# A change to a kernel

A Trainium2 kernel in Tile for eight cores. Each change is traced through the code before it is run; then its result is given, and at the end why.

## The reference

~~~python
import numpy as np
import jax
import jax.numpy as jnp
def _softmax(x, axis=-1):
    return jax.nn.softmax(x, axis=axis)
def _gelu(x):
    return jax.nn.gelu(x, approximate=True)
def _silu(x):
    return jax.nn.silu(x)
def _sigmoid(x):
    return jax.nn.sigmoid(x)
def _layernorm(x, axis=-1, eps=1e-5):
    m = jnp.mean(x, axis=axis, keepdims=True)
    v = jnp.var(x, axis=axis, keepdims=True)
    return (x - m) / jnp.sqrt(v + eps)
def _scatter_add(tgt, idx, src, axis=0):
    return tgt.at[idx].add(src)
def _segment_sum(src, seg, n):
    return jax.ops.segment_sum(src, seg, n)
kernel_name = 'mk_adj_resnorm_d2_adj_512_022de6'
def setup_float32(seed: int = 0):
    np.random.seed(seed)
    _w = jnp.asarray
    def _rec_inputs():
        import jax
        import jax.numpy as jnp
        _gk = jax.random.key(0)
        x = -0.0002928 + 1 * jax.random.normal(jax.random.fold_in(_gk, 1), (32, 512, 512), jnp.float32)
        _w = (1.0 + jnp.arange(512, dtype=jnp.float32)) ** -0.5
        _w = _w / _w.mean()
        _pij = jnp.clip(0.03125 * _w[:, None] * _w[None, :], 0.0, 1.0)
        _a = jax.random.uniform(jax.random.fold_in(_gk, 2), (512, 512)) < _pij
        _a = jnp.logical_or(_a, jnp.eye(512, dtype=bool))
        _af = _a.astype(jnp.float32)
        adj = _af
        return x, adj
    x, adj = _rec_inputs()
    def _L0_gnn_setup():
        import jax, jax.numpy as jnp
        import numpy as np
        B, N, D = (4, 2048, 512)
        H, HD = (8, 64)
        key = jax.random.key(0)
        ks = jax.random.split(key, 6)
        x = jax.random.normal(ks[0], (B, N, D), dtype=jnp.float32)
        adj = (jax.random.uniform(ks[1], (N, N)) < 0.1).astype(jnp.float32)
        adj = jnp.maximum(adj, jnp.eye(N, dtype=jnp.float32))
        s = 0.02
        Wq = jax.random.normal(ks[2], (D, H * HD), dtype=jnp.float32) * s
        Wk = jax.random.normal(ks[3], (D, H * HD), dtype=jnp.float32) * s
        Wv = jax.random.normal(ks[4], (D, H * HD), dtype=jnp.float32) * s
        bq = jnp.zeros((H * HD,), dtype=jnp.float32)
        bk = jnp.zeros((H * HD,), dtype=jnp.float32)
        bv = jnp.zeros((H * HD,), dtype=jnp.float32)
        return {'x': x, 'adj': adj, 'Wq': Wq, 'bq': bq, 'Wk': Wk, 'bk': bk, 'Wv': Wv, 'bv': bv}
    _L0_gnn_all = _L0_gnn_setup()
    _L0_gnn_in = {k: v for k, v in _L0_gnn_all.items() if k in ('Wq', 'bq', 'Wk', 'bk', 'Wv', 'bv', )}
    del _L0_gnn_all
    def _L1_gnn_setup():
        import jax, jax.numpy as jnp
        import numpy as np
        B, N, F_IN, F_OUT = (16, 2048, 512, 512)
        key = jax.random.key(0)
        k1, k2, k3 = jax.random.split(key, 3)
        x = jax.random.normal(k1, (B, N, F_IN), dtype=jnp.float32)
        adj = jax.random.uniform(k2, (N, N), dtype=jnp.float32)
        bound = np.sqrt(6.0 / F_OUT)
        weight = jax.random.uniform(k3, (F_IN, F_OUT), dtype=jnp.float32, minval=-bound, maxval=bound)
        bias = jnp.zeros((F_OUT,), dtype=jnp.float32)
        return {'x': x, 'adj': adj, 'weight': weight, 'bias': bias}
    _L1_gnn_all = _L1_gnn_setup()
    _L1_gnn_in = {k: v for k, v in _L1_gnn_all.items() if k in ('weight', 'bias', )}
    del _L1_gnn_all
    return {
        "x": x,
        "adj": adj,
        "L0_gnn_Wq": _L0_gnn_in["Wq"],
        "L0_gnn_bq": _L0_gnn_in["bq"],
        "L0_gnn_Wk": _L0_gnn_in["Wk"],
        "L0_gnn_bk": _L0_gnn_in["bk"],
        "L0_gnn_Wv": _L0_gnn_in["Wv"],
        "L0_gnn_bv": _L0_gnn_in["bv"],
        "L1_gnn_weight": _L1_gnn_in["weight"],
        "L1_gnn_bias": _L1_gnn_in["bias"],
    }
def reference_float32(x, adj, L0_gnn_Wq, L0_gnn_bq, L0_gnn_Wk, L0_gnn_bk, L0_gnn_Wv, L0_gnn_bv, L1_gnn_weight, L1_gnn_bias):
    import jax
    import jax.numpy as jnp
    def _L0_gnn_ref(x, adj, Wq, bq, Wk, bk, Wv, bv):
        import jax, jax.numpy as jnp
        import numpy as np
        B, N, D = (4, 2048, 512)
        H, HD = (8, 64)
        b, n, _ = x.shape
        q = (x @ Wq + bq).reshape(b, n, H, HD)
        k = (x @ Wk + bk).reshape(b, n, H, HD)
        v = (x @ Wv + bv).reshape(b, n, H, HD)
        scores = jnp.einsum('bihd,bjhd->bhij', q, k) / jnp.sqrt(jnp.float32(HD))
        mask = jnp.where(adj == 0, jnp.float32(-1000000000.0), jnp.float32(0.0))
        scores = scores + mask[None, None, :, :]
        weights = jax.nn.softmax(scores, axis=-1)
        out = jnp.einsum('bhij,bjhd->bihd', weights, v)
        return out.reshape(b, n, H * HD)
    def _L1_gnn_ref(x, adj, weight, bias):
        import jax, jax.numpy as jnp
        import numpy as np
        B, N, F_IN, F_OUT = (16, 2048, 512, 512)
        deg = adj.sum(axis=1)
        deg_inv_sqrt = jnp.where(deg > 0, jax.lax.rsqrt(deg), 0.0)
        norm_adj = adj * deg_inv_sqrt[:, None] * deg_inv_sqrt[None, :]
        support = jnp.einsum('bni,io->bno', x, weight)
        output = jnp.einsum('nm,bmo->bno', norm_adj, support)
        return output + bias
    x = _layernorm(x + _L0_gnn_ref(x, adj, L0_gnn_Wq, L0_gnn_bq, L0_gnn_Wk, L0_gnn_bk, L0_gnn_Wv, L0_gnn_bv), axis=-1)
    x = _layernorm(x + _L1_gnn_ref(x, adj, L1_gnn_weight, L1_gnn_bias), axis=-1)
    return x
def setup_inputs():
    return {k: jnp.asarray(v).astype(jnp.bfloat16) for k, v in setup_float32(0).items()}
def reference(**inputs):
    out = reference_float32(**{k: v.astype(jnp.float32) for k, v in inputs.items()})
    return jax.tree.map(lambda v: v.astype(jnp.bfloat16), out)
~~~

## The kernel

This version passes the check below.

~~~python
import concourse.bass as bass
import concourse.tile as tile
from concourse import mybir
from concourse.libnrt import get_dma_mask_from_physical, logical_to_physical_core_id, PhysicalAddress
from concourse.kernels.custom_comms.mesh import tile_mesh_allgather_device
from concourse.masks import make_identity
BF = mybir.dt.bfloat16
F32 = mybir.dt.float32
ALU = mybir.AluOpType
ACTF = mybir.ActivationFunctionType
ET = mybir.EngineType
NB = 4
NT = 4
NC = 4
H = 8
HD = 64
POOL_MASKS = (0, 2, 4, 10, 13)
POOL_MASKS_LAST = (0, 2, 4, 9, 11, 13)
RZ_LO, RZ_HI = 1e-15, 1e12
def input_shard_spec():
    return {"x": (("core_a", "core_b", "hbm"), None, None)}
def rank0_route(arm):
    lead = arm.logical - arm.logical % 8
    phys = logical_to_physical_core_id(lead, arm.node_id_4)
    pa = PhysicalAddress.from_phys(phys, node_id=arm.node_id_4)
    return phys, pa
def kernel(tc, ins, outs):
    nc = tc.nc
    out = outs[0]
    x, adj = ins["x"], ins["adj"]
    groups = [list(range(8))]
    from contextlib import ExitStack
    with ExitStack() as st:
        const = st.enter_context(tc.sbuf_pool(name="const", bufs=1))
        io = st.enter_context(tc.sbuf_pool(name="io", bufs=2))
        work = st.enter_context(tc.sbuf_pool(name="work", bufs=2))
        pp = st.enter_context(tc.sbuf_pool(name="pp", bufs=6))
        fbp = st.enter_context(tc.sbuf_pool(name="fbp", bufs=2))
        small = st.enter_context(tc.sbuf_pool(name="small", bufs=8))
        ps_s = st.enter_context(tc.psum_pool(name="ps_s", bufs=2))
        ps_o = st.enter_context(tc.psum_pool(name="ps_o", bufs=2))
        ps_p = st.enter_context(tc.psum_pool(name="ps_p", bufs=2))
        dram = st.enter_context(tc.tile_pool(name="dram", bufs=1, space=bass.MemoryType.DRAM))
        xs = [const.tile([128, NT, 512], BF, name=f"x{b}") for b in range(NB)]
        def xr(b):
            return x[b].rearrange("(p t) c -> p t c", t=NT)
        wt = {n: const.tile([128, NC, 512], BF, name=n) for n in
              ("L0_gnn_Wq", "L0_gnn_Wk", "L0_gnn_Wv", "L1_gnn_weight")}
        def load_w(name, eng):
            eng.dma_start(out=wt[name][:], in_=ins[name].rearrange("(k p) o -> p k o", p=128))
        adj_sb = const.tile([128, NT, 512], BF, name="adj_sb")
        bqk = const.tile([128, 2, NC], BF, name="bqk")
        bqk_f = const.tile([128, 2, NC], F32, name="bqk_f")
        bv_b = const.tile([128, 512], BF, name="bv_b")
        bg_b = const.tile([128, 512], BF, name="bg_b")
        ident = const.tile([128, 128], BF, name="ident")
        warm = const.tile([128, 512], BF, name="warm")
        mhalf = const.tile([128, NT], F32, name="mhalf")
        maskT = const.tile([128, NT, 512], BF, name="maskT")
        anT = const.tile([128, NT, 512], BF, name="anT")
        deg = const.tile([128, NT], F32, name="deg")
        dinv = const.tile([128, NT], F32, name="dinv")
        dpos = const.tile([128, NT], F32, name="dpos")
        diag = const.tile([128, NT, 128], BF, name="diag")
        rz_all = const.tile([128, NB, 4, 2, 4], F32, name="rz_all")
        actw = const.tile([128, 1], F32, name="actw")
        eps = const.tile([128, 1], F32, name="eps")
        vs = []
        for i in range(2):
            v = const.tile([128, NT, H, HD + 1], BF, name=f"v{i}")
            vs.append(v)
        okc = const.tile([128, 128], F32, name="okc")
        flag = const.tile([128, 2], F32, name="flag")
        flag_all = const.tile([128, 8, 2], F32, name="flag_all")
        cnt = const.tile([128, 1], F32, name="cnt")
        flag_sum = const.tile([128, 1], F32, name="flag_sum")
        ones = const.tile([128, 1], F32, name="ones")
        bad_i = const.tile([1, 1], mybir.dt.int32, name="bad_i")
        recv = [dram.tile([8, 128, NT * 512], BF, name=f"recv{b}") for b in range(2)]
        chunks = [(2, 0, 2), (2, 2, 4)] + [(3, t, t + 1) for t in range(NT)]
        recv_l = [const.tile([128, 7, (hi - lo) * 512], BF, name=f"recv_l{b}_{lo}") for b, lo, hi in chunks]
        fb_in = dram.tile([128, NB * NT * 512], BF, name="fb_in")
        fb_out = dram.tile([8, 128, NB * NT * 512], BF, name="fb_out")
        man = tc.manual_schedule(engines={ET.PE, ET.Activation, ET.DVE, ET.Pool, ET.SP})
        man.__enter__()
        nc.vector.memset(warm[:], 0.0)
        nc.vector.memset(mhalf[:], -0.5)
        nc.vector.memset(actw[:], 1.0)
        nc.vector.memset(eps[:], 1e-5)
        nc.vector.memset(ones[:], 1.0)
        nc.sync.dma_start(out=xs[0][:, 0:2, :], in_=xr(0)[:, 0:2, :])
        nc.scalar.dma_start(out=xs[0][:, 2:4, :], in_=xr(0)[:, 2:4, :])
        def load_w_cols(name, eng, lo, hi):
            eng.dma_start(out=wt[name][:, :, lo:hi], in_=ins[name].rearrange("(k p) o -> p k o", p=128)[:, :, lo:hi])
        load_w_cols("L0_gnn_Wq", nc.sync, 0, 256)
        load_w_cols("L0_gnn_Wk", nc.scalar, 0, 256)
        nc.sync.dma_start(out=bqk[:, 0, :], in_=ins["L0_gnn_bq"].rearrange("(k p) -> p k", p=128))
        nc.scalar.dma_start(out=bqk[:, 1, :], in_=ins["L0_gnn_bk"].rearrange("(k p) -> p k", p=128))
        make_identity(nc, ident[:])
        nc.scalar.preload_act_table_set("natural_log_exp_and_others")
        nc.sync.dma_start(out=adj_sb[:], in_=adj.rearrange("(p t) m -> p t m", t=NT))
        load_w("L0_gnn_Wv", nc.sync)
        load_w_cols("L0_gnn_Wq", nc.sync, 256, 512)
        load_w_cols("L0_gnn_Wk", nc.sync, 256, 512)
        nc.sync.dma_start(out=bv_b[:], in_=ins["L0_gnn_bv"][:].partition_broadcast(128))
        for i in range(2):
            nc.gpsimd.memset(vs[i][:, :, :, HD:HD + 1], 1.0)
        nc.sync.dma_start(out=xs[1][:], in_=xr(1))
        nc.sync.dma_start(out=bg_b[:], in_=ins["L1_gnn_bias"][:].partition_broadcast(128))
        load_w("L1_gnn_weight", nc.sync)
        nc.sync.dma_start(out=xs[2][:], in_=xr(2))
        nc.sync.dma_start(out=xs[3][:], in_=xr(3))
        pw = ps_p.tile([128, 512], F32, name="pw", tag="p")
        for i in range(6):
            nc.tensor.matmul(pw[:], warm[:, 0:128], warm[:], start=True, stop=True)
        S = [dict() for _ in range(NB)]
        def adj_deg(t):
            nc.vector.tensor_reduce(out=deg[:, t:t + 1], in_=adj_sb[:, t, :], axis=mybir.AxisListType.X, op=ALU.add)
        def adj_stats():
            nc.vector.tensor_scalar(out=dpos[:], in0=deg[:], scalar1=0.0, scalar2=None, op0=ALU.is_gt)
            nc.vector.tensor_scalar(out=dinv[:], in0=deg[:], scalar1=1e-30, scalar2=None, op0=ALU.max)
            nc.gpsimd.tensor_tensor(out=dinv[:], in0=dinv[:], in1=mhalf[:], op=ALU.pow)
            nc.vector.tensor_tensor(out=dinv[:], in0=dinv[:], in1=dpos[:], op=ALU.mult)
            for t in range(NT):
                nc.gpsimd.tensor_scalar(out=diag[:, t, :], in0=ident[:], scalar1=dinv[:, t:t + 1], scalar2=None, op0=ALU.mult)
        def adj_src(t, m):
            return adj_sb[:, t, :].rearrange("p (q m) -> p m q", m=NT)[:, m, :]
        def mask_unit(m):
            pt = ps_p.tile([128, 512], BF, name="ptT", tag="p")
            for t in range(NT):
                nc.tensor.transpose(pt[:, t * 128:(t + 1) * 128], adj_src(t, m), ident[:])
            nc.vector.tensor_scalar(out=maskT[:, m, :], in0=pt[:], scalar1=0.0, scalar2=None, op0=ALU.not_equal)
        def an_unit(m):
            pt = ps_p.tile([128, 512], F32, name="ptA", tag="p")
            for t in range(NT):
                nc.tensor.matmul(pt[:, t * 128:(t + 1) * 128], adj_src(t, m), diag[:, t, :], start=True, stop=True)
            nc.vector.tensor_scalar(out=anT[:, m, :], in0=pt[:], scalar1=dinv[:, m:m + 1], scalar2=None, op0=ALU.mult)
        def xT_unit(b, c2):
            d = S[b]
            if c2 == 0:
                d["xT"] = work.tile([128, NC, 512], BF, name="xT")
            pt = ps_p.tile([128, 2, 512], BF, name="ptx", tag="p")
            for t in range(NT):
                for c in range(2):
                    nc.tensor.transpose(pt[:, c, t * 128:(t + 1) * 128], xs[b][:, t, (2 * c2 + c) * 128:(2 * c2 + c + 1) * 128], ident[:])
            if b == 0 and c2 == 0:
                nc.scalar.copy(d["xT"][:, 0:2, :], pt[:])
            else:
                nc.vector.tensor_copy(d["xT"][:, 2 * c2:2 * c2 + 2, :], pt[:])
        def xT_dma(b):
            xT = S[b]["xT"] = work.tile([128, NC, 512], BF, name="xT")
            for t in range(NT):
                nc.sync.dma_start_transpose(out=xT[:, :, t * 128:(t + 1) * 128], in_=xr(b)[:, t, :])
        def qk_unit(b, which, m):
            d = S[b]
            w = wt["L0_gnn_Wq" if which == 0 else "L0_gnn_Wk"]
            if which == 0 and m == 0:
                d["qT"] = work.tile([128, NC, 512], BF, name="qT")
                d["kT"] = work.tile([128, NC, 512], BF, name="kT")
            dst = d["qT" if which == 0 else "kT"]
            pt = ps_p.tile([128, 512], F32, name="ptq", tag="p")
            for c in range(NC):
                nc.tensor.matmul(pt[:], w[:, c, m * 128:(m + 1) * 128], d["xT"][:, c, :], start=(c == 0), stop=(c == NC - 1))
            nc.scalar.activation(dst[:, m, :], pt[:], ACTF.Identity, bias=bqk_f[:, which, m:m + 1])
        def v_unit(b, t):
            d = S[b]
            d["v"] = vs[b % 2]
            pt = ps_p.tile([128, 512], F32, name="ptv", tag="p")
            for c in range(NC):
                nc.tensor.matmul(pt[:], d["xT"][:, c, t * 128:(t + 1) * 128], wt["L0_gnn_Wv"][:, c, :], start=(c == 0), stop=(c == NC - 1))
            nc.vector.tensor_tensor(out=d["v"][:, t, :, 0:HD], in0=pt[:].rearrange("p (h e) -> p h e", h=H),
                                    in1=bv_b[:].rearrange("p (h e) -> p h e", h=H), op=ALU.add)
        def row_stats(mv, src):
            stats = small.tile([128, 6], F32, name="stats")
            nc.vector.bn_stats(out=stats[:], in_=src)
            nc.vector.bn_aggr(out=mv, in_=stats[:])
        def rstd(mv, lo, hi):
            n = hi - lo
            lv = small.tile([128, NT], F32, name="lv")
            rs = small.tile([128, NT], F32, name="rs")
            nc.scalar.activation(lv[:, 0:n], mv[:, lo:hi, 1], ACTF.Ln, bias=eps[:])
            nc.scalar.activation(rs[:, 0:n], lv[:, 0:n], ACTF.Exp, scale=-0.5)
            return rs
        def emit_s(k):
            b, r = divmod(k, 16)
            pair, j = divmod(r, NT)
            d = S[b]
            s = d[("s", r)] = ps_s.tile([128, 2, 512], F32, name="s")
            for hh in range(2):
                lo = hh * 64
                nc.tensor.matmul(s[:, hh, :], d["kT"][lo:lo + 64, pair, j * 128:(j + 1) * 128],
                                 d["qT"][lo:lo + 64, pair, :], start=True, stop=True)
        def emit_exp(k):
            b, r = divmod(k, 16)
            p = S[b][("p", r)] = pp.tile([128, 2, 512], BF, name="p")
            nc.scalar.activation(p[:], S[b].pop(("s", r))[:], ACTF.Exp, scale=0.125)
        def emit_mask(k):
            b, r = divmod(k, 16)
            j = r % NT
            p = S[b][("p", r)]
            eng = nc.gpsimd if r in (POOL_MASKS if b + 1 < NB else POOL_MASKS_LAST) else nc.vector
            eng.tensor_tensor(out=p[:], in0=p[:], in1=maskT[:, j:j + 1, :].to_broadcast([128, 2, 512]), op=ALU.mult)
        def emit_av(k):
            b, r = divmod(k, 16)
            pair, j = divmod(r, NT)
            d = S[b]
            p = d.pop(("p", r))
            if j == 0:
                d["o"] = [ps_o.tile([128, 2, 2, HD + 1], F32, name="o") for _ in range(2)]
            for half in range(2):
                for ib in range(2):
                    i = half * 2 + ib
                    for hh in range(2):
                        nc.tensor.matmul(d["o"][half][:, ib, hh, :], p[:, hh, i * 128:(i + 1) * 128],
                                         d["v"][:, j, 2 * pair + hh, :],
                                         start=(j == 0 and ib == 0 and hh == 0), stop=(j == NT - 1 and ib == 1 and hh == 1))
        def norm(b, pair, half):
            d = S[b]
            if pair == 0 and half == 0:
                d["r"] = work.tile([128, NT, 512], BF, name="r")
                d["st1"] = small.tile([128, NT, 4, 6], F32, name="st1", bufs=2)
            o = d["o"][half]
            rz = rz_all[:, b, pair, half, :].rearrange("p (i h o) -> p i h o", i=2, h=2)
            nc.vector.reciprocal(rz, o[:, :, :, HD:HD + 1])
            dst = d["r"][:, 2 * half:2 * half + 2, pair * 128:(pair + 1) * 128].rearrange("p i (h e) -> p i h e", h=2)
            nc.vector.tensor_tensor(out=dst, in0=o[:, :, :, 0:HD], in1=rz.to_broadcast([128, 2, 2, HD]), op=ALU.mult)
        def ln1_add(b, pair, eng, lo=0, hi=NT):
            r = S[b]["r"][:, lo:hi, pair * 128:(pair + 1) * 128]
            eng.tensor_tensor(out=r, in0=r, in1=xs[b][:, lo:hi, pair * 128:(pair + 1) * 128], op=ALU.add)
        def ln1_stats(b, pair, lo=0, hi=NT):
            d = S[b]
            for t in range(lo, hi):
                nc.vector.bn_stats(out=d["st1"][:, t, pair, :], in_=d["r"][:, t, pair * 128:(pair + 1) * 128])
        def ln1_aggr(b, lo, hi):
            d = S[b]
            if lo == 0:
                d["x1"] = work.tile([128, NT, 512], BF, name="x1", bufs=1)
                d["x1b"] = work.tile([128, NT, 512], BF, name="x1b")
                d["mv1"] = small.tile([128, NT, 2], F32, name="mv1")
            for t in range(lo, hi):
                nc.vector.bn_aggr(out=d["mv1"][:, t, :], in_=d["st1"][:, t, :, :])
            d[("rs1", lo)] = rstd(d["mv1"], lo, hi)
        def ln1_norm(b, lo, hi):
            d = S[b]
            off = lo if ("rs1", lo) in d else 0
            rs = d[("rs1", off)]
            for t in range(lo, hi):
                nc.vector.tensor_scalar(out=d["x1"][:, t, :], in0=d["r"][:, t, :], scalar1=d["mv1"][:, t, 0:1],
                                        scalar2=rs[:, t - off:t - off + 1], op0=ALU.subtract, op1=ALU.mult)
                nc.gpsimd.tensor_tensor(out=d["x1b"][:, t, :], in0=d["x1"][:, t, :], in1=bg_b[:], op=ALU.add)
        def g1(b, k):
            d = S[b]
            if k == 0:
                d["uT"] = work.tile([128, NC, 512], BF, name="uT", bufs=1)
            pt = ps_p.tile([128, 512], F32, name="ptu", tag="p")
            for m in range(NT):
                nc.tensor.matmul(pt[:], d["x1"][:, m, k * 128:(k + 1) * 128], anT[:, m, :], start=(m == 0), stop=(m == NT - 1))
            nc.scalar.copy(d["uT"][:, k, :], pt[:])
        def g2_mm(b, t):
            d = S[b]
            if t == 0:
                d["y"] = io.tile([128, NT, 512], BF, name="yout")
                d["yt"] = work.tile([128, NT, 512], BF, name="yt", bufs=1)
                d["mv2"] = small.tile([128, NT, 2], F32, name="mv2")
            pt = d[("g2", t)] = ps_p.tile([128, 512], F32, name="pty", tag="p")
            for k in range(NC):
                nc.tensor.matmul(pt[:], d["uT"][:, k, t * 128:(t + 1) * 128], wt["L1_gnn_weight"][:, k, :], start=(k == 0), stop=(k == NC - 1))
        def g2_evac(b, t):
            d = S[b]
            y = d["yt"][:, t, :]
            nc.vector.tensor_tensor(out=y, in0=d.pop(("g2", t))[:], in1=d["x1b"][:, t, :], op=ALU.add)
            row_stats(d["mv2"][:, t, :], y)
        def g2_res(b, t):
            d = S[b]
            pt = d[("g2", t)] = ps_p.tile([128, 512], F32, name="pty", tag="p")
            nc.tensor.matmul(pt[:], ident[:], d["x1b"][:, t, :], start=True, stop=False)
            for k in range(NC):
                nc.tensor.matmul(pt[:], d["uT"][:, k, t * 128:(t + 1) * 128], wt["L1_gnn_weight"][:, k, :], start=False, stop=(k == NC - 1))
        def g2_res_stats(b, t):
            d = S[b]
            row_stats(d["mv2"][:, t, :], d[("g2", t)][:])
        def g2_res_norm(b, t):
            d = S[b]
            mv = d["mv2"]
            rs = rstd(mv, t, t + 1)
            nm = small.tile([128, 2], F32, name="nm2")
            nc.scalar.activation(nm[:, 0:1], mv[:, t, 0:1], ACTF.Identity, scale=-1.0)
            nc.scalar.activation(nm[:, 1:2], nm[:, 0:1], ACTF.Identity, scale=rs[:, 0:1])
            nc.scalar.activation(d["y"][:, t, :], d.pop(("g2", t))[:], ACTF.Identity, scale=rs[:, 0:1], bias=nm[:, 1:2])
        def g2(b, t):
            g2_mm(b, t)
            g2_evac(b, t)
        def ln2_rstd(b, lo, hi):
            d = S[b]
            rs = rstd(d["mv2"], lo, hi)
            nm = small.tile([128, NT], F32, name="nm")
            nc.vector.scalar_tensor_tensor(out=nm[:, 0:hi - lo], in0=d["mv2"][:, lo:hi, 0], scalar=-1.0, in1=rs[:, 0:hi - lo],
                                           op0=ALU.mult, op1=ALU.mult)
            d[("rs2", lo)] = (rs, nm)
        def ln2_norm(b, lo, hi, eng=None):
            d = S[b]
            rs, nm = d.pop(("rs2", lo))
            for t in range(lo, hi):
                if eng is None:
                    nc.scalar.activation(d["y"][:, t, :], d["yt"][:, t, :], ACTF.Identity, scale=rs[:, t - lo:t - lo + 1],
                                         bias=nm[:, t - lo:t - lo + 1])
                else:
                    eng.tensor_scalar(out=d["y"][:, t, :], in0=d["yt"][:, t, :], scalar1=d["mv2"][:, t, 0:1],
                                      scalar2=rs[:, t - lo:t - lo + 1], op0=ALU.subtract, op1=ALU.mult)
        def all_inc(arm, phys0):
            return sum(get_dma_mask_from_physical(logical_to_physical_core_id(arm.logical + r, arm.node_id_4), phys0).bit_count()
                       for r in range(1, 8))
        def send(b):
            yf = S[b]["y"][:].rearrange("p t c -> p (t c)")
            for arm in tc.SwitchCoreId([ET.Pool], n=256):
                rank = arm.logical % 8
                phys0, pa0 = rank0_route(arm)
                if rank == 0:
                    if b == 0:
                        cc.wait_entry_barrier(synchronizes=[])
                    cc.wait_inc(cc.sems[b], all_inc(arm, phys0), acquire=[recv[b][:]])
                else:
                    cc.remote_dma(recv[b][rank], yf, remote_sem=cc.sems[b], pid=pa0.pnc, routing_id=pa0.rid,
                                  dma_engine_mask=get_dma_mask_from_physical(int(arm) % 128, phys0))
            for arm in tc.SwitchCoreId([ET.SP], n=256):
                if arm.logical % 8 == 0:
                    nc.sync.dma_start(out=out[b].rearrange("(p t) c -> p (t c)", t=NT), in_=yf)
                    for r in range(1, 8):
                        nc.sync.dma_start(out=out[r * NB + b].rearrange("(p t) c -> p (t c)", t=NT), in_=recv[b][r])
        def send_chunk(b, lo, hi):
            c = chunks.index((b, lo, hi))
            sem = cc.sems[2 + c]
            y = S[b]["y"][:, lo:hi, :].rearrange("p t c -> p (t c)")
            for arm in tc.SwitchCoreId([ET.Pool], n=256):
                rank = arm.logical % 8
                phys0, pa0 = rank0_route(arm)
                if rank == 0:
                    if c == 2:
                        cc.wait_inc(sem, all_inc(arm, phys0) + 16, acquire=[recv_l[c][:], flag_all[:]])
                    else:
                        cc.wait_inc(sem, all_inc(arm, phys0), acquire=[recv_l[c][:]])
                else:
                    cc.remote_dma(recv_l[c][:, rank - 1, :], y, remote_sem=sem, pid=pa0.pnc, routing_id=pa0.rid,
                                  dma_engine_mask=get_dma_mask_from_physical(int(arm) % 128, phys0))
            dst = out.rearrange("(r b) (p t) c -> p r b (t c)", b=NB, t=NT)[:, :, b, lo * 512:hi * 512]
            for arm in tc.SwitchCoreId([ET.SP], n=256):
                if arm.logical % 8 == 0:
                    nc.sync.dma_start(out=dst[:, 0, :], in_=y)
                    nc.sync.dma_start(out=dst[:, 1:8, :], in_=recv_l[c][:])
        def flag_send():
            rz = rz_all[:].rearrange("p b q h x -> p (b q h x)")
            nc.vector.tensor_scalar(out=okc[:], in0=rz, scalar1=RZ_LO, scalar2=RZ_HI, op0=ALU.max, op1=ALU.min)
            nc.vector.tensor_tensor(out=okc[:], in0=okc[:], in1=rz, op=ALU.is_equal)
            nc.vector.tensor_reduce(out=cnt[:], in_=okc[:], axis=mybir.AxisListType.X, op=ALU.add)
            nc.vector.tensor_scalar(out=flag[:], in0=cnt[:].to_broadcast([128, 2]), scalar1=127.5, scalar2=None, op0=ALU.is_lt)
            cc.remote_dma_broadcast_einops(flag_all[:], flag[:], remote_sem=cc.sems[4], repeat="R p f -> S p R f")
        def flag_recv():
            for arm in tc.SwitchCoreId([ET.Pool], n=256):
                if arm.logical % 8 != 0:
                    cc.wait_inc(cc.sems[4], 16, acquire=[flag_all[:]])
            nc.vector.tensor_reduce(out=flag_sum[:], in_=flag_all[:, :, 0], axis=mybir.AxisListType.X, op=ALU.add)
            pt = ps_p.tile([128, 512], F32, name="ptf", tag="p")
            nc.tensor.matmul(pt[0:1, 0:1], flag_sum[:], ones[:], start=True, stop=True)
            nc.vector.tensor_copy(bad_i[:], pt[0:1, 0:1])
        def fallback():
            addm = const.tile([128, NT, 512], F32, name="addm")
            for t in range(NT):
                for m in range(NT):
                    nc.vector.tensor_scalar(out=addm[:, t, m * 128:(m + 1) * 128], in0=adj_src(t, m), scalar1=0.0, scalar2=-1e9,
                                            op0=ALU.is_equal, op1=ALU.mult)
            for b in range(NB):
                d = S[b]
                d.clear()
                for c2 in range(2):
                    xT_unit(b, c2)
                for m in range(NC):
                    qk_unit(b, 0, m)
                    qk_unit(b, 1, m)
                for t in range(NT):
                    v_unit(b, t)
                d["r"] = work.tile([128, NT, 512], BF, name="r")
                d["st1"] = small.tile([128, NT, 4, 6], F32, name="st1", bufs=2)
                for pair in range(4):
                    for t in range(NT):
                        s = ps_s.tile([128, 2, 512], F32, name="s")
                        sm = fbp.tile([128, 2, 512], F32, name="sm")
                        p = pp.tile([128, 2, 512], BF, name="p")
                        mx = small.tile([128, 2], F32, name="mx")
                        for hh in range(2):
                            lo = hh * 64
                            nc.tensor.matmul(s[:, hh, :], d["qT"][lo:lo + 64, pair, t * 128:(t + 1) * 128],
                                             d["kT"][lo:lo + 64, pair, :], start=True, stop=True)
                            nc.vector.scalar_tensor_tensor(out=sm[:, hh, :], in0=s[:, hh, :], scalar=0.125, in1=addm[:, t, :],
                                                           op0=ALU.mult, op1=ALU.add)
                        nc.vector.tensor_reduce(out=mx[:], in_=sm[:], axis=mybir.AxisListType.X, op=ALU.max)
                        nc.vector.tensor_tensor(out=sm[:], in0=sm[:], in1=mx[:].rearrange("p (h o) -> p h o", o=1).to_broadcast([128, 2, 512]),
                                                op=ALU.subtract)
                        nc.scalar.activation(p[:], sm[:], ACTF.Exp)
                        pT = pp.tile([128, 2, 512], BF, name="p")
                        pt = ps_p.tile([128, 2, 512], BF, name="ptx", tag="p")
                        for hh in range(2):
                            for j in range(NT):
                                nc.tensor.transpose(pt[:, hh, j * 128:(j + 1) * 128], p[:, hh, j * 128:(j + 1) * 128], ident[:])
                        nc.vector.tensor_copy(pT[:], pt[:])
                        o = ps_o.tile([128, 2, HD + 1], F32, name="of", tag="o")
                        for hh in range(2):
                            for j in range(NT):
                                nc.tensor.matmul(o[:, hh, :], pT[:, hh, j * 128:(j + 1) * 128], d["v"][:, j, 2 * pair + hh, :],
                                                 start=(j == 0 and hh == 0), stop=(j == NT - 1 and hh == 1))
                        rz = small.tile([128, 2, 1], F32, name="rz")
                        nc.vector.reciprocal(rz[:], o[:, :, HD:HD + 1])
                        nc.vector.tensor_tensor(out=d["r"][:, t, pair * 128:(pair + 1) * 128].rearrange("p (h e) -> p h e", h=2),
                                                in0=o[:, :, 0:HD], in1=rz[:].to_broadcast([128, 2, HD]), op=ALU.mult)
                for pair in range(4):
                    ln1_add(b, pair, nc.vector)
                    ln1_stats(b, pair)
                ln1_aggr(b, 0, NT)
                ln1_norm(b, 0, NT)
                for k in range(NC):
                    g1(b, k)
                for t in range(NT):
                    g2(b, t)
                ln2_rstd(b, 0, NT)
                ln2_norm(b, 0, NT)
                nc.sync.dma_start(out=fb_in[:, b * NT * 512:(b + 1) * NT * 512], in_=d["y"][:].rearrange("p t c -> p (t c)"))
            tile_mesh_allgather_device(tc, fb_out[:], fb_in[:], replica_groups=groups)
            for r in range(8):
                nc.sync.dma_start(out=out[r * NB:(r + 1) * NB].rearrange("b (p t) c -> p b (t c)", t=NT),
                                  in_=fb_out[r].rearrange("p (b f) -> p b f", b=NB))
        LAG = 3
        NS = 16 * NB
        from functools import partial as P
        ext = {}
        def at(slot, f):
            ext.setdefault(slot, []).append(f)
        units = {k: [] for k in range(NS + LAG)}
        def put(b, r, *us):
            units[16 * b + r].extend(us)
        d = S[0]
        d["xT"] = work.tile([128, NC, 512], BF, name="xT")
        pts = [ps_p.tile([128, 2, 512], BF, name="ptx", tag="p") for _ in range(2)]
        for th in range(2):
            for c2 in range(2):
                for c in range(2):
                    for t in (2 * th, 2 * th + 1):
                        nc.tensor.transpose(pts[c2][:, c, t * 128:(t + 1) * 128],
                                            xs[0][:, t, (2 * c2 + c) * 128:(2 * c2 + c + 1) * 128], ident[:])
        nc.vector.tensor_copy(d["xT"][:, 0:2, :], pts[0][:])
        nc.scalar.copy(d["xT"][:, 2:4, :], pts[1][:])
        nc.vector.tensor_copy(bqk_f[:], bqk[:])
        for w in range(2):
            qk_unit(0, w, 0)
        def Q(b, m):
            return P(qk_unit, b, 0, m)
        def K(b, m):
            return P(qk_unit, b, 1, m)
        def V(b, t):
            return P(v_unit, b, t)
        put(0, 0, *[P(mask_unit, m) for m in range(4)], V(0, 0))
        put(0, 1, V(0, 1), Q(0, 1))
        put(0, 2, V(0, 2), K(0, 1))
        put(0, 3, V(0, 3))
        put(0, 4, Q(0, 2))
        put(0, 5, K(0, 2))
        put(0, 6, Q(0, 3))
        put(0, 8, K(0, 3))
        at(0, P(xT_dma, 1))
        at(9, P(xT_dma, 2))
        at(24, P(xT_dma, 3))
        put(0, 10, Q(1, 0))
        put(0, 11, K(1, 0))
        put(0, 12, V(1, 0))
        put(0, 13, V(1, 1))
        put(0, 14, Q(1, 1))
        put(0, 15, K(1, 1))
        for t in range(NT):
            at(5 + 2 * t, P(adj_deg, t))
        at(12, adj_stats)
        G1 = [[P(g1, b, k) for k in range(NC)] for b in range(NB)]
        G2 = [[P(g2, b, t) for t in range(NT)] for b in range(NB)]
        put(1, 0, Q(2, 0))
        put(1, 1, V(1, 2), K(2, 0))
        put(1, 2, V(1, 3))
        for t in range(NT):
            put(1, 3 + t, P(an_unit, t))
        put(2, 0, Q(3, 0))
        put(2, 1, V(2, 2))
        put(2, 2, V(2, 3))
        put(2, 3, K(3, 0))
        for b in (1, 2):
            put(b, 4, Q(b, 2))
            put(b, 5, K(b, 2))
            put(b, 6, Q(b, 3))
            put(b, 7, K(b, 3), G1[b - 1][0])
            put(b, 8, G1[b - 1][1])
            put(b, 9, G1[b - 1][2], V(b + 1, 0))
            put(b, 10, G1[b - 1][3])
            put(b, 11, G2[b - 1][0], V(b + 1, 1))
            put(b, 12, G2[b - 1][1])
            put(b, 13, Q(b + 1, 1))
            put(b, 14, K(b + 1, 1), G2[b - 1][2])
            put(b, 15, G2[b - 1][3])
        put(3, 0, Q(3, 2))
        put(3, 1, V(3, 2))
        put(3, 2, V(3, 3))
        put(3, 3, K(3, 2))
        put(3, 4, Q(3, 3))
        put(3, 5, K(3, 3))
        put(3, 6, G1[2][0])
        put(3, 7, G1[2][1], G1[2][2])
        put(3, 8, G1[2][3])
        put(3, 9, G2[2][0], G2[2][1])
        put(3, 10, P(g2_res, 2, 2))
        put(3, 12, P(g2_res, 2, 3))
        at(59, P(g2_res_stats, 2, 2))
        at(60, P(g2_res_norm, 2, 2))
        at(61, P(g2_res_stats, 2, 3))
        at(62, P(g2_res_norm, 2, 3))
        at(64, P(send_chunk, 2, 2, 4))
        for b in range(NB):
            e = 16 * b + LAG
            for pair in range(3):
                if b + 1 == NB and pair == 2:
                    at(62, P(ln1_add, b, pair, nc.vector))
                    at(63, P(ln1_stats, b, pair))
                else:
                    at(e + 4 * pair + 4, P(ln1_add, b, pair, nc.gpsimd))
                    at(e + 4 * pair + 6, P(ln1_stats, b, pair))
            if b + 1 < NB:
                e += 16
                at(e, P(ln1_add, b, 3, nc.vector))
                at(e + 1, P(ln1_stats, b, 3))
                at(e + 1, P(ln1_aggr, b, 0, NT))
                at(e + 2, P(ln1_norm, b, 0, 2))
                at(e + (2 if b + 2 == NB else 3), P(ln1_norm, b, 2, 4))
        def run_unit(u, k):
            u()
            if u.func is g2:
                b, t = u.args
                if t % 2:
                    at(k + 1, P(ln2_rstd, b, t - 1, t + 1))
                    at(k + 2 if (b, t) != (2, 1) else k + 1, P(ln2_norm, b, t - 1, t + 1, nc.vector if (b, t) == (2, 1) else None))
                if b == 2 and t % 2:
                    at(k + 3, P(send_chunk, b, t - 1, t + 1))
                elif t == NT - 1:
                    at(k + 5, P(send, b))
        for k in range(NS + LAG):
            if k == 30:
                coll = tc.collective(replica_groups=groups, shared_outs=[flag_all[:]] + [r[:] for r in recv + recv_l], sems=2 + len(chunks))
                cc = coll.__enter__()
            if k < NS:
                if k % 2 == 0:
                    emit_s(k)
                    emit_s(k + 1)
                    emit_exp(k)
                    emit_exp(k + 1)
            if 1 <= k < NS:
                emit_mask(k - 1)
            us = units.get(k, [])
            h = (len(us) + 1) // 2
            if k % 4 == (LAG + 3) % 4:
                h = 0
            for u in us[:h]:
                run_unit(u, k)
            if k >= LAG:
                emit_av(k - LAG)
                if k % 4 == (LAG + 3) % 4 and k < NS + LAG - 1:
                    for half in range(2):
                        norm((k - LAG) // 16, (k - LAG) % 16 // 4, half)
            if k == NS - 1:
                emit_mask(k)
            for u in us[h:]:
                run_unit(u, k)
            for f in ext.get(k, []):
                f()
        b = NB - 1
        d = S[b]
        for half in range(2):
            norm(b, 3, half)
            ln1_add(b, 3, nc.vector, 2 * half, 2 * half + 2)
            ln1_stats(b, 3, 2 * half, 2 * half + 2)
            ln1_aggr(b, 2 * half, 2 * half + 2)
        for half in range(2):
            ln1_norm(b, 2 * half, 2 * half + 2)
        flag_send()
        pw = ps_p.tile([128, 512], F32, name="pw", tag="p")
        for i in range(13):
            nc.tensor.matmul(pw[:], warm[:, 0:128], warm[:], start=True, stop=True)
        d["uT"] = work.tile([128, NC, 512], BF, name="uT", bufs=1)
        accs = {}
        def g1_rows(n, part):
            if part == 0:
                accs[n] = ps_s.tile([128, 2, 512], F32, name="s")[:, 0, :].rearrange("p (k n) -> p k n", k=NC)
            acc = accs[n]
            for m in (2 * part, 2 * part + 1):
                for k in range(NC):
                    nc.tensor.matmul(acc[:, k, :], d["x1"][:, m, k * 128:(k + 1) * 128], anT[:, m, n * 128:(n + 1) * 128],
                                     start=(k == 0 and m == 0), stop=(k == NC - 1 and m == NT - 1))
            if part == 1:
                nc.scalar.copy(d["uT"][:, :, n * 128:(n + 1) * 128], acc)
        d["y"] = io.tile([128, NT, 512], BF, name="yout")
        d["mv2"] = small.tile([128, NT, 2], F32, name="mv2")
        for part in range(2):
            g1_rows(0, part)
        for t in range(NT):
            pt = ps_p.tile([128, 512], F32, name="pty", tag="p")
            nc.tensor.matmul(pt[:], ident[:], d["x1b"][:, t, :], start=True, stop=False)
            if t + 1 < NT:
                g1_rows(t + 1, 0)
            for k in range(NC):
                nc.tensor.matmul(pt[:], d["uT"][:, k, t * 128:(t + 1) * 128], wt["L1_gnn_weight"][:, k, :], start=False, stop=(k == NC - 1))
            if t + 1 < NT:
                g1_rows(t + 1, 1)
            row_stats(d["mv2"][:, t, :], pt[:])
            rs = rstd(d["mv2"], t, t + 1)
            nc.vector.tensor_scalar(out=d["y"][:, t, :], in0=pt[:], scalar1=d["mv2"][:, t, 0:1], scalar2=rs[:, 0:1],
                                    op0=ALU.subtract, op1=ALU.mult)
            send_chunk(b, t, t + 1)
        flag_recv()
        coll.__exit__(None, None, None)
        man.__exit__(None, None, None)
        bad = nc.values_load(bad_i[0:1, 0:1])
        with tc.If(bad > 0):
            fallback()
~~~

## The check

Each version is built for the chip and then run in the instruction-level simulator with its race detector on. The run must end, and the outputs must be finite and agree with the reference within bounds. A version can fail by a data race, a semaphore race, a deadlock, NaN or inf, wrong values, a read of memory that it has not written, or a refusal by the build. The simulator fills memory that was never written with NaN and refuses most reads of bytes that still belong to an earlier tile. Tile gives a tile its slot at its first write; tiles of one tag take their slots in the order in which the code first writes them, while other ready work may be reordered; a deadlock over slots is found when the kernel is built.

## Change 1, to the kernel above

~~~diff
--- before.py
+++ after.py
@@ -43,7 +43,7 @@
         dram = st.enter_context(tc.tile_pool(name="dram", bufs=1, space=bass.MemoryType.DRAM))
         xs = [const.tile([128, NT, 512], BF, name=f"x{b}") for b in range(NB)]
         def xr(b):
-            return x[b].rearrange("(p t) c -> p t c", t=NT)
+            return x[b].rearrange("(t p) c -> p t c", t=NT)
         wt = {n: const.tile([128, NC, 512], BF, name=n) for n in
               ("L0_gnn_Wq", "L0_gnn_Wk", "L0_gnn_Wv", "L1_gnn_weight")}
         def load_w(name, eng):
@@ -75,6 +75,8 @@
         cnt = const.tile([128, 1], F32, name="cnt")
         flag_sum = const.tile([128, 1], F32, name="flag_sum")
         ones = const.tile([128, 1], F32, name="ones")
+        ones_sq = const.tile([128, 128], BF, name="ones_sq")
+        dinv_row = const.tile([128, 512], BF, name="dinv_row")
         bad_i = const.tile([1, 1], mybir.dt.int32, name="bad_i")
         recv = [dram.tile([8, 128, NT * 512], BF, name=f"recv{b}") for b in range(2)]
         chunks = [(2, 0, 2), (2, 2, 4)] + [(3, t, t + 1) for t in range(NT)]
@@ -88,8 +90,10 @@
         nc.vector.memset(actw[:], 1.0)
         nc.vector.memset(eps[:], 1e-5)
         nc.vector.memset(ones[:], 1.0)
-        nc.sync.dma_start(out=xs[0][:, 0:2, :], in_=xr(0)[:, 0:2, :])
-        nc.scalar.dma_start(out=xs[0][:, 2:4, :], in_=xr(0)[:, 2:4, :])
+        nc.gpsimd.memset(ones_sq[:], 1.0)
+        xT0 = work.tile([128, NC, 512], BF, name="xT")
+        for t in range(NT):
+            (nc.sync, nc.scalar)[t % 2].dma_start_transpose(out=xT0[:, :, t * 128:(t + 1) * 128], in_=xr(0)[:, t, :])
         def load_w_cols(name, eng, lo, hi):
             eng.dma_start(out=wt[name][:, :, lo:hi], in_=ins[name].rearrange("(k p) o -> p k o", p=128)[:, :, lo:hi])
         load_w_cols("L0_gnn_Wq", nc.sync, 0, 256)
@@ -98,11 +102,15 @@
         nc.scalar.dma_start(out=bqk[:, 1, :], in_=ins["L0_gnn_bk"].rearrange("(k p) -> p k", p=128))
         make_identity(nc, ident[:])
         nc.scalar.preload_act_table_set("natural_log_exp_and_others")
-        nc.sync.dma_start(out=adj_sb[:], in_=adj.rearrange("(p t) m -> p t m", t=NT))
+        adj_r = adj.rearrange("(t p) m -> p t m", t=NT)
+        for t in range(NT):
+            nc.sync.dma_start_transpose(out=anT[:, :, t * 128:(t + 1) * 128], in_=adj_r[:, t, :])
         load_w("L0_gnn_Wv", nc.sync)
         load_w_cols("L0_gnn_Wq", nc.sync, 256, 512)
         load_w_cols("L0_gnn_Wk", nc.sync, 256, 512)
         nc.sync.dma_start(out=bv_b[:], in_=ins["L0_gnn_bv"][:].partition_broadcast(128))
+        nc.sync.dma_start(out=adj_sb[:], in_=adj_r)
+        nc.sync.dma_start(out=xs[0][:], in_=xr(0))
         for i in range(2):
             nc.gpsimd.memset(vs[i][:, :, :, HD:HD + 1], 1.0)
         nc.sync.dma_start(out=xs[1][:], in_=xr(1))
@@ -124,17 +132,16 @@
             for t in range(NT):
                 nc.gpsimd.tensor_scalar(out=diag[:, t, :], in0=ident[:], scalar1=dinv[:, t:t + 1], scalar2=None, op0=ALU.mult)
         def adj_src(t, m):
-            return adj_sb[:, t, :].rearrange("p (q m) -> p m q", m=NT)[:, m, :]
+            return adj_sb[:, t, m * 128:(m + 1) * 128]
         def mask_unit(m):
-            pt = ps_p.tile([128, 512], BF, name="ptT", tag="p")
-            for t in range(NT):
-                nc.tensor.transpose(pt[:, t * 128:(t + 1) * 128], adj_src(t, m), ident[:])
-            nc.vector.tensor_scalar(out=maskT[:, m, :], in0=pt[:], scalar1=0.0, scalar2=None, op0=ALU.not_equal)
-        def an_unit(m):
+            nc.vector.tensor_scalar(out=maskT[:, m, :], in0=anT[:, m, :], scalar1=0.0, scalar2=None, op0=ALU.not_equal)
+        def dinv_row_unit():
             pt = ps_p.tile([128, 512], F32, name="ptA", tag="p")
-            for t in range(NT):
-                nc.tensor.matmul(pt[:, t * 128:(t + 1) * 128], adj_src(t, m), diag[:, t, :], start=True, stop=True)
-            nc.vector.tensor_scalar(out=anT[:, m, :], in0=pt[:], scalar1=dinv[:, m:m + 1], scalar2=None, op0=ALU.mult)
+            nc.tensor.matmul(pt[:], ones_sq[:], diag[:].rearrange("p t q -> p (t q)"), start=True, stop=True)
+            nc.scalar.copy(dinv_row[:], pt[:])
+        def an_scale(m):
+            nc.vector.scalar_tensor_tensor(out=anT[:, m, :], in0=anT[:, m, :], scalar=dinv[:, m:m + 1], in1=dinv_row[:],
+                                           op0=ALU.mult, op1=ALU.mult)
         def xT_unit(b, c2):
             d = S[b]
             if c2 == 0:
@@ -154,7 +161,7 @@
         def qk_unit(b, which, m):
             d = S[b]
             w = wt["L0_gnn_Wq" if which == 0 else "L0_gnn_Wk"]
-            if which == 0 and m == 0:
+            if "qT" not in d:
                 d["qT"] = work.tile([128, NC, 512], BF, name="qT")
                 d["kT"] = work.tile([128, NC, 512], BF, name="kT")
             dst = d["qT" if which == 0 else "kT"]
@@ -324,9 +331,10 @@
                                   dma_engine_mask=get_dma_mask_from_physical(int(arm) % 128, phys0))
             for arm in tc.SwitchCoreId([ET.SP], n=256):
                 if arm.logical % 8 == 0:
-                    nc.sync.dma_start(out=out[b].rearrange("(p t) c -> p (t c)", t=NT), in_=yf)
+                    nc.sync.dma_start(out=out[b].rearrange("(t p) c -> p t c", t=NT), in_=S[b]["y"][:])
                     for r in range(1, 8):
-                        nc.sync.dma_start(out=out[r * NB + b].rearrange("(p t) c -> p (t c)", t=NT), in_=recv[b][r])
+                        nc.sync.dma_start(out=out[r * NB + b].rearrange("(t p) c -> p t c", t=NT),
+                                          in_=recv[b][r].rearrange("p (t c) -> p t c", t=NT))
         def send_chunk(b, lo, hi):
             c = chunks.index((b, lo, hi))
             sem = cc.sems[2 + c]
@@ -342,11 +350,13 @@
                 else:
                     cc.remote_dma(recv_l[c][:, rank - 1, :], y, remote_sem=sem, pid=pa0.pnc, routing_id=pa0.rid,
                                   dma_engine_mask=get_dma_mask_from_physical(int(arm) % 128, phys0))
-            dst = out.rearrange("(r b) (p t) c -> p r b (t c)", b=NB, t=NT)[:, :, b, lo * 512:hi * 512]
+            dst = out.rearrange("(r b) (t p) c -> p r b t c", b=NB, t=NT)[:, :, b, lo:hi, :]
             for arm in tc.SwitchCoreId([ET.SP], n=256):
                 if arm.logical % 8 == 0:
-                    nc.sync.dma_start(out=dst[:, 0, :], in_=y)
-                    nc.sync.dma_start(out=dst[:, 1:8, :], in_=recv_l[c][:])
+                    nc.sync.dma_start(out=dst[:, 0], in_=S[b]["y"][:, lo:hi, :])
+                    rv = recv_l[c][:].rearrange("p r (t c) -> p r t c", c=512)
+                    for t in range(lo, hi):
+                        nc.sync.dma_start(out=dst[:, 1:8, t - lo], in_=rv[:, :, t - lo])
         def flag_send():
             rz = rz_all[:].rearrange("p b q h x -> p (b q h x)")
             nc.vector.tensor_scalar(out=okc[:], in0=rz, scalar1=RZ_LO, scalar2=RZ_HI, op0=ALU.max, op1=ALU.min)
@@ -425,8 +435,9 @@
                 nc.sync.dma_start(out=fb_in[:, b * NT * 512:(b + 1) * NT * 512], in_=d["y"][:].rearrange("p t c -> p (t c)"))
             tile_mesh_allgather_device(tc, fb_out[:], fb_in[:], replica_groups=groups)
             for r in range(8):
-                nc.sync.dma_start(out=out[r * NB:(r + 1) * NB].rearrange("b (p t) c -> p b (t c)", t=NT),
-                                  in_=fb_out[r].rearrange("p (b f) -> p b f", b=NB))
+                for b in range(NB):
+                    nc.sync.dma_start(out=out[r * NB + b].rearrange("(t p) c -> p t c", t=NT),
+                                      in_=fb_out[r][:, b * NT * 512:(b + 1) * NT * 512].rearrange("p (t c) -> p t c", t=NT))
         LAG = 3
         NS = 16 * NB
         from functools import partial as P
@@ -437,18 +448,9 @@
         def put(b, r, *us):
             units[16 * b + r].extend(us)
         d = S[0]
-        d["xT"] = work.tile([128, NC, 512], BF, name="xT")
-        pts = [ps_p.tile([128, 2, 512], BF, name="ptx", tag="p") for _ in range(2)]
-        for th in range(2):
-            for c2 in range(2):
-                for c in range(2):
-                    for t in (2 * th, 2 * th + 1):
-                        nc.tensor.transpose(pts[c2][:, c, t * 128:(t + 1) * 128],
-                                            xs[0][:, t, (2 * c2 + c) * 128:(2 * c2 + c + 1) * 128], ident[:])
-        nc.vector.tensor_copy(d["xT"][:, 0:2, :], pts[0][:])
-        nc.scalar.copy(d["xT"][:, 2:4, :], pts[1][:])
+        d["xT"] = xT0
         nc.vector.tensor_copy(bqk_f[:], bqk[:])
-        for w in range(2):
+        for w in (1, 0):
             qk_unit(0, w, 0)
         def Q(b, m):
             return P(qk_unit, b, 0, m)
@@ -456,7 +458,9 @@
             return P(qk_unit, b, 1, m)
         def V(b, t):
             return P(v_unit, b, t)
-        put(0, 0, *[P(mask_unit, m) for m in range(4)], V(0, 0))
+        put(0, 0, V(0, 0))
+        for m in range(4):
+            mask_unit(m)
         put(0, 1, V(0, 1), Q(0, 1))
         put(0, 2, V(0, 2), K(0, 1))
         put(0, 3, V(0, 3))
@@ -481,8 +485,9 @@
         put(1, 0, Q(2, 0))
         put(1, 1, V(1, 2), K(2, 0))
         put(1, 2, V(1, 3))
+        put(1, 1, P(dinv_row_unit))
         for t in range(NT):
-            put(1, 3 + t, P(an_unit, t))
+            at(18 + t, P(an_scale, t))
         put(2, 0, Q(3, 0))
         put(2, 1, V(2, 2))
         put(2, 2, V(2, 3))
~~~

### Trace

**Step 1. The hunks in order.**
- `xr`: node order becomes `(t p)`. This touches every x load.
- New const tiles `ones_sq` [128,128] BF and `dinv_row` [128,512] BF.
- Prologue: the `xs[0]` loads become four `dma_start_transpose` calls into `xT0` (pool `work`, name "xT"), alternating SP and ACT. A Pool memset of `ones_sq` is added.
- Adjacency: four SP transposes into `anT`. The `adj_sb` and `xs[0]` loads move later on SP.
- `adj_src` becomes a contiguous slice. `mask_unit` reads `anT`. `an_unit` is replaced by `dinv_row_unit` (tag "p") and the in-place `an_scale`.
- `qk_unit`: allocation is now guarded by `"qT" not in d`.
- `send`, `send_chunk` and the fallback's output copy write in `(t p)` order.
- Prologue PE transposes are removed; K goes before Q; the masks run before the loop; slots 17 to 21 take the new scaling.

**Step 2. Is node order consistent everywhere?** With `xr`, `xs[b][p,t,:]` is node t·128+p. The transpose of `xr(0)[:, t, :]` gives `xT0[f,c,t*128+q]` = x[t·128+q, c·128+f].
- For t=0, column 5 is node 5. For t=2, it is node 261. For t=3, column 127 is node 511.
- `v_unit` takes columns t·128 onward, so `v[p,t]` is node t·128+p. `emit_s` with j puts keys j·128+p on partitions and queries 0..511 on columns.
- `emit_av` takes query block i, and `norm` writes `r` at block i. `ln1_add` then adds `xs[b][:, t, ...]`, the same node.

`adj_sb` uses `adj_r`, also `(t p)`, so `deg[p,t]` is the row sum of node t·128+p. No place is left in the old order on the input side.

**Step 3. Does `anT` hold what mask and GCN need?** `anT[p,m,t*128+q]` = adj[t·128+q, m·128+p]. The mask wants key on partition and query on column, with adj[query,key], so `maskT[:, m, :]` matches.

For the scale, `diag[p,t,q]` = δ(p,q)·dinv[p,t]. `ones_sq` transposed times `diag` viewed as 512 columns gives dinv[q,t] at column t·128+q, in every partition. `an_scale(m)` multiplies by `dinv[:, m:m+1]` and this row, giving adj[n,m]·dinv[n]·dinv[m]. A column sum has one nonzero term, so copying to BF loses nothing beyond the rounding already in `diag`. The values agree with the reference's `norm_adj`.

**Step 4. Is the in-place scaling of `anT` ordered against its readers?** Writers and readers in program order:
- SP transposes.
- `mask_unit(m)` for m=0..3, called before the loop.
- `an_scale` in ext slots 18, 19, 20 and 21.
- First `g1(0,0)`, placed by `put(b, 7, ...)` with b=1, slot 23.

`dinv_row_unit` is the third unit of slot 17, after `V(1,2)` and `K(2,0)`; three units give h=2, so it runs after `emit_av(14)`. `adj_stats` runs in ext slot 12, so `diag` and `dinv` come earlier. `deg` is complete at slot 11 (5+2·3). Tile tracks the RAW and WAR dependencies, so the mask's DVE read precedes the DVE overwrite. No unscaled read reaches `g1`.

**Step 5. Two transposing queues at the start: can they corrupt each other?** `(nc.sync, nc.scalar)[t % 2].dma_start_transpose` puts t=0,2 on SP and t=1,3 on ACT. The Trainium skill, on DMA (Silent corruption: two transposing streams in flight at once), says a later stream must wait for the earlier one's full completion. The code writes no wait, but Tile generates all semaphores and serializes transposing DMAs of different streams. In written order the transposes are SP t=0, ACT t=1, SP t=2, ACT t=3, then SP's adjacency transposes. Each of these waits points backward in the scheduled order, so no cycle forms between the queues. How `manual_schedule` treats this edge is not printed; its name and engine list bear on order, and the rest of the kernel relies on tracked dependencies under it. This remains the place of most doubt.

Are the transposes legal? Input is BF, 128 rows, destination SBUF, issued from HWDGE engines. Destination offsets are t·256 bytes with padded tile bases, hence 32-byte aligned. `xT_dma` has the same shapes, [128,512] into [128,4,128], and the 2-byte, multiple-of-16 and SBUF rules of that page all hold.

**Step 6. Slots and tags.** `xT0` carries `name="xT"`, and tiles stored under a subscript such as `d["xT"]` can only be keyed by that name, so it is the first of tag "xT". First-write order is `xT0`, batch 1 (slot 0), batch 2 (slot 9), batch 3 (slot 24), with 2 slots. Batch 2's write waits for batch 0's last reader, `K(0,3)` at slot 8. That comes before it in order, so it closes.

`qk_unit(0,1,0)` now runs first. The guard makes both tiles then, and Q finds "qT" present. For batches 1 to 3 Q(b,0) still comes first. In `fallback`, `d.clear()` empties the guard.

Tag "p" in `ps_p` has 2 slots. Each unit writes, evacuates and frees in order; the new "ptA" is drained by the ACT copy. [128,512] F32 is one bank. Nothing holds a slot across a wait on a later tile.

**Step 7. Engine order at the start.** DVE: memsets, `bqk_f` copy, four masks waiting on SP's transposes, then `v_unit`. SP's transposes wait on nothing from DVE. ACT: two transposes, Wk and bias loads, table load, then the `qk_unit` activations, which need `bqk_f` and PE. The removed PE transposes carried no hand-written wait. `adj_sb` is loaded before `adj_deg(0)` in slot 5, and `xs[0]` before `ln1_add(0,0)` in slot 7; both are tracked. `ones_sq` is memset in full on Pool before slot 17. No cycle appears.

**Step 8. Space, since the total is close.** Per partition, padded to 32 bytes:
- Const without the additions: xs and wt 32768, adj_sb, maskT and anT 12288, biases 2112, ident 256, warm 1024, diag 1024, rz_all 512, v 8320, okc 512, small ones 416, recv_l 57344, addm 8192. Together 124768.
- io 8192, work 53248, pp 12288, fbp 8192, small 3072.

That is 209760. The additions are 256+1024, giving 211040 against about 208 KiB. It fits with about 1,800 bytes left. Any scratch inside the allgather helper is not printed.

**Step 9. Output shapes.** `send`: `out[b]` as [128,4,512] from `y` [128,4,512]; `recv[b][r]` [128,2048] splits to the same shape.

`send_chunk`: `dst` is [128,8,hi-lo,512].
- For chunk (2,2,4), `dst[:, 0]` is [128,2,512] and matches `y[:, 2:4, :]`. `rv` is [128,7,2,512]; t=2 uses index 0 and t=3 uses index 1, each [128,7,512].
- For (3,3,4) only index 0 is used.

The Pool arms, semaphore counts and `acquire` lists are untouched, and the SP reads still cover exactly the `recv_l` bytes acquired. The fallback's per-b copy slices 2048 columns, which matches.

**Step 10. Operand legality.** `scalar_tensor_tensor` has two SBUF inputs, both from partition 0, and an F32 pointer scalar in the same quadrant; output equals input exactly. `ones_sq` and `diag` are BF in SBUF with N=512. The ACT copy reads one bank. `mask_unit` is a single-source SBUF operation. All are permitted.

**Step 11. Weighing.** No fault was found in values, order, slots, space or shapes. The riskiest new access is the pair of SP and ACT transposing streams into `xT0`, closed by Tile's serialization of transposing streams. The next is the in-place `anT` scaling, closed by `at(18 + t, ...)` falling after the masks and before slot 23. The forecast is a pass.

Verdict before the run: it passes the check (chance of passing: 83 in 100).

### Result

The version passed the check.

## Why change 1 passed

A near version gave wrong values:

~~~text
AssertionError: relative error 3.208689e-01 > 2e-2
assert 0.32086885879370053 < 0.02
~~~

From that version to this one:

~~~diff
--- before.py
+++ after.py
@@ -94,5 +94,5 @@
         xT0 = work.tile([128, NC, 512], BF, name="xT")
         for t in range(NT):
-            nc.sync.dma_start_transpose(out=xT0[:, :, t * 128:(t + 1) * 128], in_=xr(0)[:, t, :])
+            (nc.sync, nc.scalar)[t % 2].dma_start_transpose(out=xT0[:, :, t * 128:(t + 1) * 128], in_=xr(0)[:, t, :])
         def load_w_cols(name, eng, lo, hi):
             eng.dma_start(out=wt[name][:, :, lo:hi], in_=ins[name].rearrange("(k p) o -> p k o", p=128)[:, :, lo:hi])
@@ -486,7 +486,7 @@
         put(1, 1, V(1, 2), K(2, 0))
         put(1, 2, V(1, 3))
-        put(1, 3, P(dinv_row_unit))
+        put(1, 1, P(dinv_row_unit))
         for t in range(NT):
-            at(20 + t, P(an_scale, t))
+            at(18 + t, P(an_scale, t))
         put(2, 0, Q(3, 0))
         put(2, 1, V(2, 2))
~~~

The place most easily broken is the in-place scaling of `anT`. The tile first holds raw adjacency, is read by `mask_unit`, and must be fully rescaled before `g1` uses it as `norm_adj`.

`put(b, 7, K(b, 3), G1[b - 1][0])` with b=1 puts the first `g1(0, 0)` in slot 23. It reads `anT[:, m, :]` for all four m. Within a slot the loop runs units first, then `ext`.

Here `at(18 + t, P(an_scale, t))` runs the scalings in slots 18 to 21, after `dinv_row_unit` in slot 17, so all four precede slot 23.

In the near version, `put(1, 3, P(dinv_row_unit))` is slot 19 and `at(20 + t, ...)` gives 20 to 23. `an_scale(3)` is then an `ext` entry of slot 23, behind `g1(0, 0)`. That call multiplies by unscaled `anT[:, 3, :]`, so `uT[:, 0, :]` of batch 0 carries raw adjacency for source nodes 384 to 511. `G1[0][1]` in slot 24 already sees it scaled.

The deciding rule, from the code and the Tile notes, is that dependencies follow the order in which accesses are written. The late scaling is simply held behind the read, so no race is reported, only `relative error 3.208689e-01 > 2e-2`. A run with only this hunk changed: not run.

The trace in hindsight. The forecast was right. Step 4 decided it: scalings in slots 18 to 21, first `g1(0,0)` in slot 23. Step 11 ranked this risk second, behind the SP and ACT transposes.

Step 6 is false in "Each unit writes, evacuates and frees in order": `g2_res(2, 2)` writes its tile in slot 58 and `g2_res_norm` releases it in slot 60; `g2_res(2, 3)` runs from slot 60 to 62. Its "Nothing holds a slot across a wait on a later tile" is false too: in the tail `pt` stays open while `g1_rows(t + 1, 0)` needs a `ps_s` slot for a later tile. The change does not touch those lines.

Step 6 guessed how the tag of `xT0` is keyed. Step 5 rested on unprinted `manual_schedule` behaviour, and step 8 on the unprinted allgather helper. The pass settles space and slots for the build; it settles nothing about two transpose streams on a chip. Step 8's 211040 bytes recount correctly.

To carry over. When a scheduled kernel rescales a tile in place over several slots, compare the slot of the last rescaling with that of the first consumer, and within a shared slot check which list runs first: Tile preserves the written order and reports no race if that order is wrong.
